# A change to a kernel

A Trainium2 kernel in Tile for eight cores. Each change is traced through the code before it is run; then its result is given, and at the end why.

## The inputs

From the reference program:

~~~python
kernel_name = 'mk_adj_preln_d2_adj_r2_da2dc6'
_drawn_inputs = setup_float32
def setup_float32(seed: int=0):
    np.random.seed(seed)
    _w = jnp.asarray
    def _rec_inputs():
        import jax
        import jax.numpy as jnp
        _gk = jax.random.key(0)
        x = -0.0002037 + 1 * jax.random.normal(jax.random.fold_in(_gk, 1), (5000, 128), jnp.float32)
        _a = jax.random.bernoulli(jax.random.fold_in(_gk, 2), 0.0004, (5000, 5000))
        _a = jnp.logical_or(_a, jnp.swapaxes(_a, -1, -2))
        _a = jnp.logical_or(_a, jnp.eye(5000, dtype=bool))
        _af = _a.astype(jnp.float32)
        adj = _af
        return (x, adj)
    x, adj = _rec_inputs()
    def _L0_gnn_setup():
        import jax, jax.numpy as jnp
        import numpy as np
        N = 5000
        F = 128
        C = 16
        AL = 0.1
        EPS = 1e-12
        key = jax.random.key(0)
        k1, k2, k3, k4 = jax.random.split(key, 4)
        A = (jax.random.uniform(k1, (N, N)) > 0.99).astype(jnp.float32)
        x = jax.random.normal(k2, (N, F), dtype=jnp.float32)
        h0 = jax.random.normal(k3, (N, F), dtype=jnp.float32)
        labels = jax.random.randint(k4, (N,), 0, C)
        y = jax.nn.one_hot(labels, C, dtype=jnp.float32)
        return {'input': x, 'A': A, 'h0': h0, 'y': y}
    _L0_gnn_all = _L0_gnn_setup()
    _L0_gnn_in = {k: v for k, v in _L0_gnn_all.items() if k in ('h0', 'y')}
    del _L0_gnn_all
    def _L1_gnn_setup():
        import jax, jax.numpy as jnp
        import numpy as np
        N = 5000
        NFEAT = 128
        NHID = 128
        key = jax.random.key(0)
        k1, k2, k3, k4 = jax.random.split(key, 4)
        x = jax.random.normal(k1, (N, NFEAT), dtype=jnp.float32)
        adj = jax.random.uniform(k2, (N, N), dtype=jnp.float32)
        stdv = 1.0 / np.sqrt(NHID)
        weight = jax.random.uniform(k3, (2 * NFEAT, NHID), dtype=jnp.float32, minval=-stdv, maxval=stdv)
        bias = jax.random.uniform(k4, (NHID,), dtype=jnp.float32, minval=-stdv, maxval=stdv)
        return {'x': x, 'adj': adj, 'weight': weight, 'bias': bias}
    _L1_gnn_all = _L1_gnn_setup()
    _L1_gnn_in = {k: v for k, v in _L1_gnn_all.items() if k in ('weight', 'bias')}
    del _L1_gnn_all
    return {'x': x, 'adj': adj, 'L0_gnn_h0': _L0_gnn_in['h0'], 'L0_gnn_y': _L0_gnn_in['y'], 'L1_gnn_weight': _L1_gnn_in['weight'], 'L1_gnn_bias': _L1_gnn_in['bias']}
def setup_float32(seed=0):
    import zlib
    import numpy as np
    out = dict(_drawn_inputs(seed))
    spreads = {}
    factors = {'L1_gnn_bias': 3.172}
    for name, (base, spread) in spreads.items():
        noise = np.random.default_rng([zlib.crc32(name.encode()), seed]).standard_normal(out[name].shape)
        drawn = base * np.exp(spread * noise) if base else spread * noise
        out[name] = jnp.asarray(drawn.astype(out[name].dtype))
    for name, factor in factors.items():
        out[name] = (out[name] * factor).astype(out[name].dtype)
    return out
def setup_inputs():
    return {k: jnp.asarray(v).astype(jnp.bfloat16) for k, v in setup_float32(0).items()}
~~~

## The kernel

This version passes the check below.

~~~python
import contextlib
from concourse import mybir, bass
from concourse.expressions import smin
BF = mybir.dt.bfloat16
F32 = mybir.dt.float32
U16 = mybir.dt.uint16
ALU = mybir.AluOpType
ACTF = mybir.ActivationFunctionType
ENG = mybir.EngineType
N = 5000
F = 128
P = 128
NB = 40
NC = 5
NG = NB * NC
GROUPS = [list(range(8))]
LAST = N - P
BATCH = 16
NJ = (NG + BATCH - 1) // BATCH
LOOK = 2
POOL_EV = 8
PAT = "R p f -> S p R f"
def input_shard_spec():
    return {}
def kernel(tc, ins, outs):
    nc = tc.nc
    x, adj, h0, y = ins["x"], ins["adj"], ins["L0_gnn_h0"], ins["L0_gnn_y"]
    w, bias = ins["L1_gnn_weight"], ins["L1_gnn_bias"]
    out = outs[0]
    with contextlib.ExitStack() as es:
        cp = es.enter_context(tc.sbuf_pool(name="const", bufs=1))
        wk = es.enter_context(tc.sbuf_pool(name="work", bufs=2))
        yyp = es.enter_context(tc.psum_pool(name="yyp", bufs=3))
        acp = es.enter_context(tc.psum_pool(name="acp", bufs=2))
        es.enter_context(tc.manual_schedule(engines={ENG.PE, ENG.Activation, ENG.DVE, ENG.Pool, ENG.SP}))
        ynat = cp.tile([P, NB, 16], BF, name="ynat")
        xT = cp.tile([P, NB * P], BF, name="xT")
        AT = cp.tile([P, NG, P], BF, name="AT")
        yown = cp.tile([P, NC, 16], BF, name="yown")
        x39 = cp.tile([P, F], BF, name="x39")
        apad = cp.tile([P, NC, P], BF, name="apad")
        xo = cp.tile([P, NC, F], BF, name="xo")
        ho = cp.tile([P, NC, F], BF, name="ho")
        wsb = cp.tile([P, 2, F], BF, name="wsb")
        bpad = cp.tile([P, F], BF, name="bpad")
        eps = cp.tile([P, 1], F32, name="eps")
        wz = cp.tile([P, 512], BF, name="wz")
        nc.vector.memset(wz[:], 0.0)
        nc.vector.memset(eps[:], 1e-5)
        nc.vector.memset(apad[:], 0.0)
        nc.vector.memset(bpad[:], 0.0)
        nc.scalar.dma_start(out=ynat[:, 0:39, :], in_=y[0:4992, :].rearrange("(b p) c -> p b c", p=P))
        nc.sync.dma_start_transpose(out=xT[:, 0:3072].unsqueeze(1), in_=x[0:3072, :])
        def rows(eng):
            pid = eng.partition_id()
            return eng.snap(pid * 640), eng.snap(smin(pid * 640 + 512, LAST))
        rs, rs4 = rows(nc.sync)
        nc.sync.dma_start_transpose(out=xT[:, 3072:4992].unsqueeze(1), in_=x[3072:4992, :])
        def load_at(t, b0, nb):
            if t == 4:
                src = adj[bass.ds(rs4, P), :]
            else:
                q, e = divmod(t, 2)
                src = adj[bass.ds(rs + 256 * q, 256), :].rearrange("(p two) c -> two p c", two=2)[e]
            nc.sync.dma_start_transpose(out=AT[:, NB * t + b0:NB * t + b0 + nb, :], in_=src[:, b0 * P:(b0 + nb) * P])
        load_at(0, 0, 16)
        load_at(0, 16, 23)
        load_at(1, 0, 39)
        load_at(2, 0, 39)
        load_at(3, 0, 39)
        load_at(4, 0, 24)
        load_at(4, 24, 15)
        warm = cp.tile([P, 1], F32, name="warm")
        nc.scalar.activation(out=warm[:], in_=eps[:], func=ACTF.Sqrt)
        ident = cp.tile([P, P], BF, name="ident")
        cmat = cp.tile([P, P], BF, name="cmat")
        nc.gpsimd.memset(ident[:], 0.0)
        nc.gpsimd.affine_select(out=ident[:], in_=ident[:], compare_op=ALU.not_equal, fill=1.0,
                                base=0, pattern=[[-1, P]], channel_multiplier=1)
        nc.gpsimd.memset(cmat[:], -1.0 / F)
        nc.gpsimd.affine_select(out=cmat[:], in_=cmat[:], compare_op=ALU.not_equal, fill=1.0 - 1.0 / F,
                                base=0, pattern=[[-1, P]], channel_multiplier=1)
        rp, rp4 = rows(nc.gpsimd)
        def load_own(dst, src):
            nc.gpsimd.dma_start(out=dst[:, 0:4, :].rearrange("p (q two) f -> p q (two f)", q=2),
                                in_=src[bass.ds(rp, 512), :].rearrange("(q p two) f -> p q (two f)", q=2, two=2))
            nc.gpsimd.dma_start(out=dst[:, 4, :], in_=src[bass.ds(rp4, P), :])
        load_own(yown, y)
        nc.gpsimd.dma_start(out=ynat[:, 39, :], in_=y[LAST:N, :])
        nc.gpsimd.dma_start(out=x39[:], in_=x[LAST:N, :])
        def load_late():
            for q in range(2):
                nc.gpsimd.dma_start(out=apad[:, 2 * q:2 * q + 2, 120:128],
                                    in_=adj[bass.ds(rp + 256 * q, 256), 4992:5000].rearrange("(p two) c -> p two c", two=2))
            nc.gpsimd.dma_start(out=apad[:, 4, 120:128], in_=adj[bass.ds(rp4, P), 4992:5000])
            load_own(xo, x)
            load_own(ho, h0)
            nc.gpsimd.dma_start(out=wsb[:], in_=w[:, :].rearrange("(k p) f -> p k f", p=P))
            nc.gpsimd.dma_start(out=bpad[0:1, :], in_=bias[:].rearrange("(o f) -> o f", o=1))
        invf = cp.tile([P, 1], BF, name="invf")
        nc.vector.memset(invf[:], 1.0 / F)
        ones = cp.tile([P, P], BF, name="ones")
        nc.vector.memset(ones[:], 1.0)
        ypad = cp.tile([P, 5, 4, 4, 32], BF, name="ypad")
        nc.vector.memset(ypad[:], 0.0)
        yopad = cp.tile([P, NC, 4, 32], BF, name="yopad")
        nc.vector.memset(yopad[:], 0.0)
        wt = yyp.tile([P, 8, P], F32, name="wt", tag="yy")
        for i in range(9):
            nc.tensor.matmul(wt[:, 0:4, :], lhsT=wz[:, 0:P], rhs=wz[:], start=True, stop=True)
        yT = cp.tile([P, 20, P], BF, name="yT")
        yoT = cp.tile([P, NC, P], BF, name="yoT")
        def emit_yprep():
            yn = ynat[:].rearrange("p (k h r) c -> p k h r c", h=2, r=4)
            for g in range(4):
                eng = nc.vector if g < 2 else nc.gpsimd
                eng.tensor_copy(out=ypad[:, :, :, g, 0:16], in_=yn[:, :, g % 2, :, :])
            nc.vector.tensor_copy(out=yopad[:, :, :, 0:16], in_=yown[:].unsqueeze(2).to_broadcast([P, NC, 4, 16]))
            tr0 = yyp.tile([P, 16, P], BF, name="tr0", tag="yy")
            tr1 = yyp.tile([P, 16, P], BF, name="tr1", tag="yy")
            for i in range(8):
                nc.tensor.transpose(tr0[:, i, :], ypad[:, i // 4, i % 4, :, :].rearrange("p g c -> p (g c)"), ident[:])
            for t in range(NC):
                nc.tensor.transpose(tr0[:, 8 + t, :], yopad[:, t, :, :].rearrange("p g c -> p (g c)"), ident[:])
            for i in range(8, 20):
                nc.tensor.transpose(tr1[:, i - 8, :], ypad[:, i // 4, i % 4, :, :].rearrange("p g c -> p (g c)"), ident[:])
            nc.vector.tensor_copy(out=yoT[:], in_=tr0[:, 8:13, :])
            nc.vector.tensor_copy(out=yT[:, 0:8, :], in_=tr0[:, 0:8, :])
            nc.vector.tensor_copy(out=yT[:, 8:20, :], in_=tr1[:, 0:12, :])
        ybs = {}
        def emit_yy(j):
            if j >= NJ:
                return
            n = min(BATCH, NG - BATCH * j)
            tiles = [yyp.tile([P, 8, P], F32, name="yy", tag="yy") for _ in range(n // 8)]
            for r in range(4):
                for g in range(n // 4):
                    G = BATCH * j + 4 * g + r
                    t, b = divmod(G, NB)
                    k = b // 8
                    nc.tensor.matmul(tiles[g // 2][:, 4 * (g % 2) + r, :], lhsT=yT[32 * g:32 * g + 32, 4 * k + r, :],
                                     rhs=yoT[32 * g:32 * g + 32, t, :], start=True, stop=True)
            yb = wk.tile([P, BATCH, P], BF, name="yb", bufs=LOOK + 3)
            nc.scalar.copy(out=yb[:, 0:8, :], in_=tiles[0][:])
            if n > 8:
                e = 8 if j < 4 else POOL_EV
                nc.scalar.copy(out=yb[:, 8:8 + e, :], in_=tiles[1][:, 0:e, :])
                if e < 8:
                    nc.gpsimd.tensor_copy(out=yb[:, 8 + e:16, :], in_=tiles[1][:, e:8, :])
            ybs[j] = yb
        sqT = cp.tile([P, NB * P], BF, name="sqT")
        uall = cp.tile([P, NB, F], BF, name="uall")
        hall = cp.tile([P, NB, F], BF, name="hall")
        rstd = cp.tile([P, NB], F32, name="rstd")
        spss = {}
        def emit_sums(i, b0, b1):
            if b0 not in spss:
                spss[b0] = acp.tile([P, 2, NB], F32, name="sps", tag="acc")
            src = (xT, sqT)[i]
            for b in range(b0, b1):
                nc.tensor.matmul(spss[b0][:, i, b - b0:b - b0 + 1], lhsT=src[:, b * P:(b + 1) * P], rhs=invf[:],
                                 start=True, stop=True)
        def emit_sq(b0, b1):
            nc.vector.tensor_tensor(out=sqT[:, b0 * P:b1 * P], in0=xT[:, b0 * P:b1 * P], in1=xT[:, b0 * P:b1 * P],
                                    op=ALU.mult)
        def emit_rstd(b0, b1):
            n = b1 - b0
            sps = spss[b0]
            st = wk.tile([P, NB], F32, name="st")
            nc.vector.tensor_copy(out=st[:, 0:n], in_=sps[:, 0, 0:n])
            var = wk.tile([P, NB], F32, name="var")
            nc.vector.tensor_tensor(out=var[:, 0:n], in0=st[:, 0:n], in1=st[:, 0:n], op=ALU.mult)
            nc.vector.tensor_tensor(out=var[:, 0:n], in0=sps[:, 1, 0:n], in1=var[:, 0:n], op=ALU.subtract)
            nc.vector.tensor_scalar(out=var[:, 0:n], in0=var[:, 0:n], scalar1=0.0, scalar2=None, op0=ALU.max)
            std = wk.tile([P, NB], F32, name="std")
            nc.scalar.activation(out=std[:, 0:n], in_=var[:, 0:n], func=ACTF.Sqrt, bias=eps[:])
            nc.vector.reciprocal(out=rstd[:, b0:b1], in_=std[:, 0:n])
        def emit_center(k):
            cps = yyp.tile([P, 8, F], F32, name="cps", tag="yy")
            for r in range(8):
                nc.tensor.matmul(cps[:, r, :], lhsT=xT[:, (k + r) * P:(k + r + 1) * P], rhs=cmat[:], start=True, stop=True)
            nc.scalar.activation(out=uall[:, k:k + 8, :], in_=cps[:], func=ACTF.Relu)
        def emit_scale(eng, k):
            eng.tensor_tensor(out=hall[:, k:k + 8, :], in0=uall[:, k:k + 8, :],
                              in1=rstd[:, k:k + 8].unsqueeze(2).to_broadcast([P, 8, F]), op=ALU.mult)
        emit_sq(0, 24)
        for k in (0, 8, 16):
            emit_center(k)
        emit_sums(0, 0, 24)
        emit_sums(1, 0, 24)
        emit_yprep()
        load_late()
        emit_rstd(0, 24)
        emit_yy(0)
        for k in (0, 8, 16):
            emit_scale(nc.gpsimd, k)
        pa = acp.tile([P, NC + 1, P], BF, name="pa", tag="acc")
        nc.tensor.transpose(pa[:, NC, :], x39[:], ident[:])
        nc.vector.tensor_copy(out=xT[:, 4992:5120], in_=pa[:, NC, :])
        emit_sq(24, 40)
        emit_center(24)
        emit_center(32)
        emit_sums(0, 24, 40)
        emit_sums(1, 24, 40)
        emit_rstd(24, 40)
        emit_yy(1)
        emit_scale(nc.gpsimd, 24)
        emit_scale(nc.gpsimd, 32)
        xb = cp.tile([P, NC, F], F32, name="xb")
        x1 = cp.tile([P, NC, F], F32, name="x1")
        uTA = [cp.tile([P, 2 * P], BF, name=f"uT{q}") for q in range(2)]
        uTB = cp.tile([P, P], BF, name="uTB")
        gA = cp.tile([P, 4, F], BF, name="gA")
        gB = cp.tile([P, F], BF, name="gB")
        accs = {}
        Ws = {}
        def split(j):
            n = min(BATCH, NG - BATCH * j)
            return n, (n if j < 3 or j > 10 else 9)
        def emit_mult_pool(j):
            if j >= NJ:
                return
            n, d = split(j)
            W = wk.tile([P, BATCH, P], BF, name="W", bufs=4)
            Ws[j] = W
            if d < n:
                G = BATCH * j
                nc.gpsimd.tensor_tensor(out=W[:, d:n, :], in0=ybs[j][:, d:n, :], in1=AT[:, G + d:G + n, :], op=ALU.mult)
        def emit_mult(j):
            n, d = split(j)
            W = Ws.pop(j)
            WA = wk.tile([P, BATCH, P], BF, name="WA", bufs=3)
            yb = ybs.pop(j)
            G = BATCH * j
            nc.vector.tensor_tensor(out=W[:, 0:d, :], in0=yb[:, 0:d, :], in1=AT[:, G:G + d, :], op=ALU.mult)
            nc.vector.tensor_single_scalar(out=WA[:, 0:n, :].bitcast(U16), in_=W[:, 0:n, :].bitcast(U16), scalar=0x7FFF,
                                           op=ALU.bitwise_and)
            return W, WA
        def emit_wh(j, W, WA):
            n = min(BATCH, NG - BATCH * j)
            for r in range(n):
                t, b = divmod(BATCH * j + r, NB)
                if b == 0:
                    accs[t] = acp.tile([P, 512], F32, name="acc", tag="acc")
                acc = accs[t]
                nc.tensor.matmul(acc[:, 0:F], lhsT=W[:, r, :], rhs=hall[:, b, :], start=(b == 0), stop=(b == NB - 1),
                                 skip_group_check=True)
                nc.tensor.matmul(acc[:, F:F + 1], lhsT=WA[:, r, :], rhs=ones[:, 0:1], start=False, stop=(b == NB - 1),
                                 skip_group_check=True)
        mvs = {}
        us = {}
        def emit_x1(t):
            acc = accs[t]
            l1 = wk.tile([P, 1], F32, name="l1")
            nc.vector.tensor_scalar(out=l1[:], in0=acc[:, F:F + 1], scalar1=1e-12, scalar2=1.0 / 0.9, op0=ALU.max, op1=ALU.mult)
            rl = wk.tile([P, 1], F32, name="rl")
            nc.vector.reciprocal(out=rl[:], in_=l1[:])
            nc.vector.scalar_tensor_tensor(out=x1[:, t, :], in0=acc[:, 0:F], scalar=rl[:], in1=xb[:, t, :],
                                           op0=ALU.mult, op1=ALU.add)
            bs = wk.tile([P, 6], F32, name="bs")
            nc.vector.bn_stats(out=bs[:], in_=x1[:, t, :])
            mv = wk.tile([P, 2], F32, name="mv")
            nc.vector.bn_aggr(out=mv[:], in_=bs[:])
            sd = wk.tile([P, 1], F32, name="sd")
            nc.scalar.activation(out=sd[:], in_=mv[:, 1:2], func=ACTF.Sqrt, bias=eps[:])
            mvs[t] = (mv, sd)
        def emit_u(t):
            mv, sd = mvs.pop(t)
            rd = wk.tile([P, 1], F32, name="rd")
            nc.vector.reciprocal(out=rd[:], in_=sd[:])
            u = wk.tile([P, F], BF, name="u")
            nc.vector.tensor_scalar(out=u[:], in0=x1[:, t, :], scalar1=mv[:, 0:1], scalar2=rd[:], op0=ALU.subtract, op1=ALU.mult)
            us[t] = u
        def emit_uT(t):
            u = us.pop(t)
            ups = accs[t][:, 192:256].bitcast(BF)
            nc.tensor.transpose(ups, u[:], ident[:])
            if t < 4:
                q, e = divmod(t, 2)
                dst = uTA[q][:].rearrange("k (p two) -> k two p", two=2)[:, e, :]
            else:
                dst = uTB[:]
            nc.scalar.activation(out=dst, in_=ups, func=ACTF.Relu)
        def emit_g(t):
            gps = accs[t][:, 256:512]
            if t == 4:
                nc.tensor.matmul(gps[:, 0:F], lhsT=uTB[:], rhs=wsb[:, 1, :], start=True, stop=True)
                nc.vector.tensor_copy(out=gB[:], in_=gps[:, 0:F])
            else:
                q = t // 2
                for e in range(2):
                    nc.tensor.matmul(gps[:, e * F:(e + 1) * F], lhsT=uTA[q][:, e * P:(e + 1) * P], rhs=wsb[:, 1, :],
                                     start=True, stop=True)
                nc.scalar.copy(out=gA[:, 2 * q:2 * q + 2, :].rearrange("p e f -> p (e f)"), in_=gps)
        endj = [(NB * t + NB - 1) // BATCH for t in range(NC)]
        prev = None
        emit_mult_pool(0)
        for j in range(NJ + 1):
            for t in (1, 3):
                if j == endj[t] + 4:
                    emit_g(t)
            emit_yy(j + LOOK)
            for t in range(4):
                if j == endj[t] + 3:
                    emit_u(t)
            emit_mult_pool(j + 1)
            ww = emit_mult(j) if j < NJ else None
            if j == 1:
                for t in range(NC):
                    nc.tensor.transpose(pa[:, t, :], apad[:, t, :], ident[:])
                nc.vector.tensor_copy(out=AT[:].rearrange("p (t b) i -> p t b i", t=NC)[:, :, 39, :], in_=pa[:, 0:NC, :])
                nc.vector.scalar_tensor_tensor(out=xb[:], in0=ho[:], scalar=0.1, in1=xo[:], op0=ALU.mult, op1=ALU.add)
            for t in range(4):
                if j == endj[t] + 2:
                    emit_x1(t)
            if prev is not None:
                emit_wh(j - 1, *prev)
            for t in range(4):
                if j == endj[t] + 3:
                    emit_uT(t)
            prev = ww
        emit_x1(4)
        gallA = cp.tile([P, 8, 4 * F], BF, name="gallA")
        gallB = cp.tile([P, 8, F], BF, name="gallB")
        fin = [cp.tile([P, 2, F], BF, name=f"fin{q}") for q in range(3)]
        oall = [cp.tile([P, 8, 2 * F], BF, name=f"oall{q}") for q in range(2)] + [cp.tile([P, 8, F], BF, name="oall2")]
        shared = [gallA[:], gallB[:], oall[0][:], oall[1][:], oall[2][:]]
        with tc.collective(replica_groups=GROUPS, shared_outs=shared, sems=5) as cc:
            sem = cc.sems
            cc.remote_dma_broadcast_einops(gallA[:], gA[:].rearrange("p t f -> p (t f)"), remote_sem=sem[0], repeat=PAT)
            emit_u(4)
            emit_uT(4)
            emit_g(4)
            cc.remote_dma_broadcast_einops(gallB[:], gB[:], remote_sem=sem[1], repeat=PAT)
            cc.wait_inc(sem[0], 16, acquire=[gallA[:]])
            cc.wait_inc(sem[1], 16, acquire=[gallB[:]])
            ac2 = [yyp.tile([P, 2, 512], F32, name="ac2", tag="yy") for _ in range(3)]
            def a2(t):
                q, e = divmod(t, 2)
                return ac2[q][:, e, 0:F]
            for t in range(NC):
                nc.tensor.matmul(a2(t), lhsT=ones[:], rhs=bpad[:], start=True, stop=False)
                if t < 4:
                    q, e = divmod(t, 2)
                    ust = uTA[q][:].rearrange("k (p two) -> k two p", two=2)[:, e, :]
                else:
                    ust = uTB[:]
                nc.tensor.matmul(a2(t), lhsT=ust, rhs=wsb[:, 0, :], start=False, stop=False)
            def bulk(t):
                for c in range(8):
                    for k in range(4):
                        nc.tensor.matmul(a2(t), lhsT=AT[:, NB * t + 5 * c + k, :], rhs=gallA[:, c, k * F:(k + 1) * F],
                                         start=False, stop=False)
            def rest(t):
                for c in range(8):
                    nc.tensor.matmul(a2(t), lhsT=AT[:, NB * t + 5 * c + 4, :], rhs=gallB[:, c, :], start=False, stop=(c == 7))
            def finish(t):
                q, e = divmod(t, 2)
                nc.vector.scalar_tensor_tensor(out=fin[q][:, e, :], in0=a2(t), scalar=0.0, in1=x1[:, t, :],
                                               op0=ALU.max, op1=ALU.add)
            def send(q):
                src = fin[q][:].rearrange("p e f -> p (e f)") if q < 2 else fin[2][:, 0, :]
                cc.remote_dma_broadcast_einops(oall[q][:], src, remote_sem=sem[2 + q], repeat=PAT)
            bulk(0)
            bulk(1)
            rest(0)
            finish(0)
            rest(1)
            finish(1)
            send(0)
            for t in range(2, NC):
                bulk(t)
                rest(t)
                finish(t)
                if t == 3:
                    send(1)
            send(2)
            for q in range(3):
                cc.wait_inc(sem[2 + q], 16, acquire=[oall[q][:]])
        o = out[0:4480, :].rearrange("(c r) f -> r c f", r=640)
        for q in range(2):
            nc.sync.dma_start(out=o[256 * q:256 * q + 256].rearrange("(p two) c f -> p c two f", two=2),
                              in_=oall[q][:, 0:7, :].rearrange("p c (two f) -> p c two f", two=2))
            nc.scalar.dma_start(out=out[4480 + 256 * q:4736 + 256 * q, :].rearrange("(p two) f -> p two f", two=2),
                                in_=oall[q][:, 7, :].rearrange("p (two f) -> p two f", two=2))
        nc.sync.dma_start(out=o[512:640].rearrange("p c f -> p c f"), in_=oall[2][:, 0:7, :])
        nc.scalar.dma_start(out=out[4992:5000, :], in_=oall[2][120:128, 7, :])
~~~

## The check

Each version is built for the chip and then run in the instruction-level simulator with its race detector on. The run must end, and the outputs must be finite and agree with the reference within bounds. A version can fail by a data race, a semaphore race, a deadlock, NaN or inf, wrong values, a read of memory that it has not written, or a refusal by the build. The simulator fills memory that was never written with NaN and refuses most reads of bytes that still belong to an earlier tile. Tile gives a tile its slot at its first write; tiles of one tag take their slots in the order in which the code first writes them, while other ready work may be reordered; a deadlock over slots is found when the kernel is built.

## Change 1, to the kernel above

~~~diff
--- before.py
+++ after.py
@@ -18,7 +18,6 @@
 BATCH = 16
 NJ = (NG + BATCH - 1) // BATCH
 LOOK = 2
-POOL_EV = 8
 PAT = "R p f -> S p R f"
 def input_shard_spec():
     return {}
@@ -88,11 +87,11 @@
         load_own(yown, y)
         nc.gpsimd.dma_start(out=ynat[:, 39, :], in_=y[LAST:N, :])
         nc.gpsimd.dma_start(out=x39[:], in_=x[LAST:N, :])
+        for q in range(2):
+            nc.gpsimd.dma_start(out=apad[:, 2 * q:2 * q + 2, 120:128],
+                                in_=adj[bass.ds(rp + 256 * q, 256), 4992:5000].rearrange("(p two) c -> p two c", two=2))
+        nc.gpsimd.dma_start(out=apad[:, 4, 120:128], in_=adj[bass.ds(rp4, P), 4992:5000])
         def load_late():
-            for q in range(2):
-                nc.gpsimd.dma_start(out=apad[:, 2 * q:2 * q + 2, 120:128],
-                                    in_=adj[bass.ds(rp + 256 * q, 256), 4992:5000].rearrange("(p two) c -> p two c", two=2))
-            nc.gpsimd.dma_start(out=apad[:, 4, 120:128], in_=adj[bass.ds(rp4, P), 4992:5000])
             load_own(xo, x)
             load_own(ho, h0)
             nc.gpsimd.dma_start(out=wsb[:], in_=w[:, :].rearrange("(k p) f -> p k f", p=P))
@@ -124,12 +123,16 @@
                 nc.tensor.transpose(tr0[:, 8 + t, :], yopad[:, t, :, :].rearrange("p g c -> p (g c)"), ident[:])
             for i in range(8, 20):
                 nc.tensor.transpose(tr1[:, i - 8, :], ypad[:, i // 4, i % 4, :, :].rearrange("p g c -> p (g c)"), ident[:])
+            return tr0, tr1
+        def emit_yT(tr0, tr1):
             nc.vector.tensor_copy(out=yoT[:], in_=tr0[:, 8:13, :])
             nc.vector.tensor_copy(out=yT[:, 0:8, :], in_=tr0[:, 0:8, :])
             nc.vector.tensor_copy(out=yT[:, 8:20, :], in_=tr1[:, 0:12, :])
         ybs = {}
-        def emit_yy(j):
+        def emit_yy(j, mid=()):
             if j >= NJ:
+                for f in mid:
+                    f()
                 return
             n = min(BATCH, NG - BATCH * j)
             tiles = [yyp.tile([P, 8, P], F32, name="yy", tag="yy") for _ in range(n // 8)]
@@ -142,11 +145,10 @@
                                      rhs=yoT[32 * g:32 * g + 32, t, :], start=True, stop=True)
             yb = wk.tile([P, BATCH, P], BF, name="yb", bufs=LOOK + 3)
             nc.scalar.copy(out=yb[:, 0:8, :], in_=tiles[0][:])
+            for f in mid:
+                f()
             if n > 8:
-                e = 8 if j < 4 else POOL_EV
-                nc.scalar.copy(out=yb[:, 8:8 + e, :], in_=tiles[1][:, 0:e, :])
-                if e < 8:
-                    nc.gpsimd.tensor_copy(out=yb[:, 8 + e:16, :], in_=tiles[1][:, e:8, :])
+                nc.scalar.copy(out=yb[:, 8:16, :], in_=tiles[1][:])
             ybs[j] = yb
         sqT = cp.tile([P, NB * P], BF, name="sqT")
         uall = cp.tile([P, NB, F], BF, name="uall")
@@ -188,22 +190,26 @@
             emit_center(k)
         emit_sums(0, 0, 24)
         emit_sums(1, 0, 24)
-        emit_yprep()
-        load_late()
+        trs = emit_yprep()
         emit_rstd(0, 24)
-        emit_yy(0)
+        emit_yT(*trs)
         for k in (0, 8, 16):
             emit_scale(nc.gpsimd, k)
+        emit_yy(0)
         pa = acp.tile([P, NC + 1, P], BF, name="pa", tag="acc")
         nc.tensor.transpose(pa[:, NC, :], x39[:], ident[:])
+        for t in range(NC):
+            nc.tensor.transpose(pa[:, t, :], apad[:, t, :], ident[:])
         nc.vector.tensor_copy(out=xT[:, 4992:5120], in_=pa[:, NC, :])
+        nc.vector.tensor_copy(out=AT[:].rearrange("p (t b) i -> p t b i", t=NC)[:, :, 39, :], in_=pa[:, 0:NC, :])
         emit_sq(24, 40)
+        emit_yy(1)
+        emit_sums(0, 24, 40)
+        emit_sums(1, 24, 40)
         emit_center(24)
         emit_center(32)
-        emit_sums(0, 24, 40)
-        emit_sums(1, 24, 40)
         emit_rstd(24, 40)
-        emit_yy(1)
+        load_late()
         emit_scale(nc.gpsimd, 24)
         emit_scale(nc.gpsimd, 32)
         xb = cp.tile([P, NC, F], F32, name="xb")
@@ -213,32 +219,33 @@
         gA = cp.tile([P, 4, F], BF, name="gA")
         gB = cp.tile([P, F], BF, name="gB")
         accs = {}
-        Ws = {}
+        Ws, WAs = {}, {}
         def split(j):
             n = min(BATCH, NG - BATCH * j)
-            return n, (n if j < 3 or j > 10 else 9)
+            return n, (n if j < 3 or j > 10 else 10)
         def emit_mult_pool(j):
             if j >= NJ:
                 return
             n, d = split(j)
-            W = wk.tile([P, BATCH, P], BF, name="W", bufs=4)
+            W = wk.tile([P, BATCH, P], BF, name="W", bufs=5)
             Ws[j] = W
             if d < n:
                 G = BATCH * j
                 nc.gpsimd.tensor_tensor(out=W[:, d:n, :], in0=ybs[j][:, d:n, :], in1=AT[:, G + d:G + n, :], op=ALU.mult)
         def emit_mult(j):
             n, d = split(j)
-            W = Ws.pop(j)
+            G = BATCH * j
+            nc.vector.tensor_tensor(out=Ws[j][:, 0:d, :], in0=ybs.pop(j)[:, 0:d, :], in1=AT[:, G:G + d, :], op=ALU.mult)
+        def emit_abs(j):
+            n, d = split(j)
             WA = wk.tile([P, BATCH, P], BF, name="WA", bufs=3)
-            yb = ybs.pop(j)
-            G = BATCH * j
-            nc.vector.tensor_tensor(out=W[:, 0:d, :], in0=yb[:, 0:d, :], in1=AT[:, G:G + d, :], op=ALU.mult)
-            nc.vector.tensor_single_scalar(out=WA[:, 0:n, :].bitcast(U16), in_=W[:, 0:n, :].bitcast(U16), scalar=0x7FFF,
+            nc.vector.tensor_single_scalar(out=WA[:, 0:n, :].bitcast(U16), in_=Ws[j][:, 0:n, :].bitcast(U16), scalar=0x7FFF,
                                            op=ALU.bitwise_and)
-            return W, WA
-        def emit_wh(j, W, WA):
+            WAs[j] = WA
+        def emit_wh(j, r0=0, r1=BATCH):
             n = min(BATCH, NG - BATCH * j)
-            for r in range(n):
+            W, WA = Ws[j], WAs[j]
+            for r in range(r0, min(r1, n)):
                 t, b = divmod(BATCH * j + r, NB)
                 if b == 0:
                     accs[t] = acp.tile([P, 512], F32, name="acc", tag="acc")
@@ -247,8 +254,7 @@
                                  skip_group_check=True)
                 nc.tensor.matmul(acc[:, F:F + 1], lhsT=WA[:, r, :], rhs=ones[:, 0:1], start=False, stop=(b == NB - 1),
                                  skip_group_check=True)
-        mvs = {}
-        us = {}
+        l1s, bss, mvs, sds, us = {}, {}, {}, {}, {}
         def emit_x1(t):
             acc = accs[t]
             l1 = wk.tile([P, 1], F32, name="l1")
@@ -257,69 +263,81 @@
             nc.vector.reciprocal(out=rl[:], in_=l1[:])
             nc.vector.scalar_tensor_tensor(out=x1[:, t, :], in0=acc[:, 0:F], scalar=rl[:], in1=xb[:, t, :],
                                            op0=ALU.mult, op1=ALU.add)
+        def emit_bn(t):
             bs = wk.tile([P, 6], F32, name="bs")
             nc.vector.bn_stats(out=bs[:], in_=x1[:, t, :])
             mv = wk.tile([P, 2], F32, name="mv")
             nc.vector.bn_aggr(out=mv[:], in_=bs[:])
+            mvs[t] = mv
+        def emit_sqrt(t):
             sd = wk.tile([P, 1], F32, name="sd")
-            nc.scalar.activation(out=sd[:], in_=mv[:, 1:2], func=ACTF.Sqrt, bias=eps[:])
-            mvs[t] = (mv, sd)
+            nc.scalar.activation(out=sd[:], in_=mvs[t][:, 1:2], func=ACTF.Sqrt, bias=eps[:])
+            sds[t] = sd
         def emit_u(t):
-            mv, sd = mvs.pop(t)
             rd = wk.tile([P, 1], F32, name="rd")
-            nc.vector.reciprocal(out=rd[:], in_=sd[:])
+            nc.vector.reciprocal(out=rd[:], in_=sds[t][:])
             u = wk.tile([P, F], BF, name="u")
-            nc.vector.tensor_scalar(out=u[:], in0=x1[:, t, :], scalar1=mv[:, 0:1], scalar2=rd[:], op0=ALU.subtract, op1=ALU.mult)
+            nc.vector.tensor_scalar(out=u[:], in0=x1[:, t, :], scalar1=mvs[t][:, 0:1], scalar2=rd[:], op0=ALU.subtract,
+                                    op1=ALU.mult)
             us[t] = u
         def emit_uT(t):
-            u = us.pop(t)
-            ups = accs[t][:, 192:256].bitcast(BF)
-            nc.tensor.transpose(ups, u[:], ident[:])
+            nc.tensor.transpose(accs[t][:, 192:256].bitcast(BF), us[t][:], ident[:])
+        def emit_relu(t):
             if t < 4:
                 q, e = divmod(t, 2)
                 dst = uTA[q][:].rearrange("k (p two) -> k two p", two=2)[:, e, :]
             else:
                 dst = uTB[:]
-            nc.scalar.activation(out=dst, in_=ups, func=ACTF.Relu)
-        def emit_g(t):
-            gps = accs[t][:, 256:512]
-            if t == 4:
-                nc.tensor.matmul(gps[:, 0:F], lhsT=uTB[:], rhs=wsb[:, 1, :], start=True, stop=True)
-                nc.vector.tensor_copy(out=gB[:], in_=gps[:, 0:F])
+            nc.vector.tensor_scalar(out=dst, in0=accs[t][:, 192:256].bitcast(BF), scalar1=0.0, scalar2=None, op0=ALU.max)
+        def emit_g(q):
+            gps = yyp.tile([P, 2, F], F32, name="gps", tag="yy")
+            if q == 2:
+                nc.tensor.matmul(gps[:, 0, :], lhsT=uTB[:], rhs=wsb[:, 1, :], start=True, stop=True)
+                nc.scalar.copy(out=gB[:], in_=gps[:, 0, :])
             else:
-                q = t // 2
                 for e in range(2):
-                    nc.tensor.matmul(gps[:, e * F:(e + 1) * F], lhsT=uTA[q][:, e * P:(e + 1) * P], rhs=wsb[:, 1, :],
+                    nc.tensor.matmul(gps[:, e, :], lhsT=uTA[q][:, e * P:(e + 1) * P], rhs=wsb[:, 1, :],
                                      start=True, stop=True)
-                nc.scalar.copy(out=gA[:, 2 * q:2 * q + 2, :].rearrange("p e f -> p (e f)"), in_=gps)
-        endj = [(NB * t + NB - 1) // BATCH for t in range(NC)]
-        prev = None
+                nc.scalar.copy(out=gA[:, 2 * q:2 * q + 2, :], in_=gps[:])
+        plan = {}
+        for t in range(4):
+            e = (NB * t + NB - 1) // BATCH
+            if t % 2 == 0:
+                links = [("B", 2, emit_x1), ("A", 3, emit_bn), ("S", 3, emit_sqrt), ("B", 3, emit_u), ("T", 3, emit_uT),
+                         ("A", 4, emit_relu)]
+            else:
+                links = [("A", 3, emit_x1), ("B", 3, emit_bn), ("S", 4, emit_sqrt), ("A", 4, emit_u), ("P", 4, emit_uT),
+                         ("B", 4, emit_relu)]
+            for slot, off, f in links:
+                plan.setdefault((slot, e + off), []).append((f, t))
+        def run(slot, j):
+            for f, t in plan.get((slot, j), []):
+                f(t)
         emit_mult_pool(0)
         for j in range(NJ + 1):
-            for t in (1, 3):
-                if j == endj[t] + 4:
-                    emit_g(t)
-            emit_yy(j + LOOK)
-            for t in range(4):
-                if j == endj[t] + 3:
-                    emit_u(t)
             emit_mult_pool(j + 1)
-            ww = emit_mult(j) if j < NJ else None
+            early = any(f is emit_bn for f, t in plan.get(("A", j), []))
+            if not early:
+                emit_yy(j + LOOK, mid=[lambda: run("S", j)])
+            if j < NJ:
+                emit_mult(j)
             if j == 1:
-                for t in range(NC):
-                    nc.tensor.transpose(pa[:, t, :], apad[:, t, :], ident[:])
-                nc.vector.tensor_copy(out=AT[:].rearrange("p (t b) i -> p t b i", t=NC)[:, :, 39, :], in_=pa[:, 0:NC, :])
                 nc.vector.scalar_tensor_tensor(out=xb[:], in0=ho[:], scalar=0.1, in1=xo[:], op0=ALU.mult, op1=ALU.add)
-            for t in range(4):
-                if j == endj[t] + 2:
-                    emit_x1(t)
-            if prev is not None:
-                emit_wh(j - 1, *prev)
-            for t in range(4):
-                if j == endj[t] + 3:
-                    emit_uT(t)
-            prev = ww
+            run("A", j)
+            if early:
+                emit_yy(j + LOOK, mid=[lambda: run("S", j)])
+            if j > 0:
+                emit_abs(j - 1)
+            run("B", j)
+            run("P", j)
+            if j > 0:
+                emit_wh(j - 1)
+            run("T", j)
+            if j == NJ - 1:
+                emit_g(0)
         emit_x1(4)
+        emit_bn(4)
+        emit_g(1)
         gallA = cp.tile([P, 8, 4 * F], BF, name="gallA")
         gallB = cp.tile([P, 8, F], BF, name="gallB")
         fin = [cp.tile([P, 2, F], BF, name=f"fin{q}") for q in range(3)]
@@ -328,9 +346,11 @@
         with tc.collective(replica_groups=GROUPS, shared_outs=shared, sems=5) as cc:
             sem = cc.sems
             cc.remote_dma_broadcast_einops(gallA[:], gA[:].rearrange("p t f -> p (t f)"), remote_sem=sem[0], repeat=PAT)
+            emit_sqrt(4)
             emit_u(4)
             emit_uT(4)
-            emit_g(4)
+            emit_relu(4)
+            emit_g(2)
             cc.remote_dma_broadcast_einops(gallB[:], gB[:], remote_sem=sem[1], repeat=PAT)
             cc.wait_inc(sem[0], 16, acquire=[gallA[:]])
             cc.wait_inc(sem[1], 16, acquire=[gallB[:]])
~~~

### Trace

1. The diff, hunk by hunk.
 - `POOL_EV` goes, and with it the Pool branch of the `yb` evacuation (PSUM tag "yy").
 - Three `apad` DMAs move from `load_late` to the early Pool queue.
 - `emit_yprep` returns `tr0`, `tr1`; `emit_yT` copies them.
 - `emit_yy` gains `mid` and copies `yb[:, 8:16, :]` on ACT.
 - Prologue: `emit_yT` follows `emit_rstd(0, 24)`; the `pa` transposes and the copy to block 39 of `AT` come early; `emit_yy(1)` and the sums precede the centers; `load_late()` moves down.
 - `split` gives 10 to DVE; "W" gets 5 buffers; `emit_abs` splits off; `emit_wh` reads `Ws`, `WAs`.
 - The tail chain per row tile splits into `emit_x1`, `emit_bn`, `emit_sqrt`, `emit_u`, `emit_uT`, `emit_relu`; `emit_g` uses a "yy" tile.
 - `plan` and `run` place the links in slots S, A, B, P, T; the loop body is reordered.
 - Collective part: `emit_sqrt(4)`, `emit_relu(4)`, `emit_g(2)`.

2. Early `apad` loads. Does anything write `apad` after the DMA? `nc.vector.memset(apad[:], 0.0)` is emitted first, and Tile orders the DMA write behind it. `rp` and `rp4` exist at that point. The five transposes `pa[:, t, :], apad[:, t, :]` follow in code. This closes.

3. "yy" slots in the prologue, two banks each, three slots: wt s0, cps0 s1, cps8 s2, cps16 s0, tr0 s1, tr1 s2, yy0 s0 and s1, yy1 s2 and s0, cps24 s1, cps32 s2. Does an in-order queue block? yy0's second tile needs the `tr0` copies, which sit on DVE behind `emit_rstd(0, 24)`. That needs the ACT Sqrt, which stands behind only three Relus, and PE's sums, which precede the transposes. yy1 waits on the `tr1` copy and on `yb[:, 0:8, :]` of yy0, both emitted earlier. No cycle.

4. "acc" slots, two of one bank each: sps(0), pa, sps(24), acc0, acc1, and so on. sps(24) waits for the DVE reads in `emit_rstd(0, 24)`, already emitted. `emit_sums(0, 24, 40)` reads block 39 of `xT`, written by `nc.vector.tensor_copy(out=xT[:, 4992:5120], ...)` ahead of it. Block 39 of `AT` is written before every `emit_mult`; the DMA transposes cover blocks 0 to 38 only. This closes too.

5. "W", "WA", "yb". `emit_mult_pool(3)` writes W3 at j=2 before DVE writes W2, so the first writes run W0, W1, W3, W2, W4. W5 is first written at j=4 and takes W0's slot, whose last reader is `emit_wh(0)` at j=1. W8 at j=7 takes W3's slot, last read at j=4. WA has three buffers with one live at a time. `yb` for j+2 takes the slot of j-3. No block is found. At j=12, n is 8 and `emit_abs(12)` at j=13 covers `0:8`.

6. The loop body's emission order is: `emit_mult_pool`, `emit_yy` with S (if not early), `emit_mult`, `run("A", j)`, `emit_yy` with S (if early), `emit_abs(j - 1)`, `run("B", j)`, `run("P", j)`, `emit_wh(j - 1)`, `run("T", j)`. The ends e are 2, 4, 7, 9 for t = 0 to 3.

7. Even tiles, t=0: x1 in B at j=4, after `emit_wh(2)` at j=3. At j=5: bn in A, so `early` holds and the S slot comes after A; Sqrt reads a written `mvs[0]`; u in B, uT in T. At j=6: relu in A. Does acc2 find a slot? Its first write is G=80, in `emit_wh(5)` at j=6, after relu(0) in A. The order is right. For t=2 the same links fall at j=9, 10 and 11.

8. Odd tiles, t=1: x1 in A at j=7, bn in B at j=7, Sqrt in S at j=8, u in A at j=8. Then come `("P", 4, emit_uT)` and `("B", 4, emit_relu)`, both at j=8. By step 6 `run("B", j)` stands before `run("P", j)`. Is the relu therefore emitted before the transpose that feeds it? Yes: at j=8 the code emits `emit_relu(1)`, which reads `accs[1][:, 192:256].bitcast(BF)`, and only then `emit_uT(1)`, which writes those columns.

9. Does an earlier write cover these bytes under the name acc1? `emit_wh` writes `acc[:, 0:F]` and `acc[:, F:F + 1]`, columns 0 to 128, bytes 0 to 515. The range read is bytes 768 to 1023. `emit_g` no longer touches acc. Nothing writes them in acc1 before j=8. In the rotation of step 4, acc1 follows sps(24) and sps(0), each `[P, 2, NB]` fp32, 320 bytes, so the bytes were never written in that bank. If acc1 had pa's slot instead, the bytes would hold pa's transposes, 1536 bytes, another tile's data. Either way the DVE read is of bytes that acc1 does not own by a write.

10. Can Tile reverse the pair? Dependencies follow code order: a read followed by a write is a write-after-read, so the transpose waits for the relu. `manual_schedule` lists PE, DVE and the others, so each queue keeps code order as well. The Trainium skill's PSUM page says the `first_mm` flag clears only status bits and not data, so no matmul of the group initialises columns 192 to 255.

11. The same order recurs for t=3: e=9, and u, relu and uT fall at j=13. acc3 follows acc1 in its slot, whose columns 192 to 255 were by then written by the late transpose of acc1. There the read meets an earlier tile's bytes, which the simulator refuses outright. So even if the first read only delivered NaN, the second is a foreign read.

12. Remaining places. `emit_g(0)` at j=12 reads `uTA[0]`, formally written at j=6 and j=8. `emit_g(1)` follows j=13. The DVE relu takes one PSUM input in bf16 at an aligned address and writes SBUF, which the skill's PSUM page allows. For t=4 the calls run Sqrt, u, uT, relu, g, in the right order. `emit_g` copies from a "yy" tile on ACT, whose earlier users are evacuated. No further fault appears.

13. Weighing. The read in `emit_relu(1)` ahead of its producer is certain on every schedule, since code order fixes it, and it comes before any output. The forecast is a read of unwritten, or foreign, PSUM at j=8; NaN carried onward is the lesser alternative name for the same fault.

Verdict before the run: it reads memory that it has not written, or goes out of bounds (chance of passing: 3 in 100).

### Result

The version read memory that it had not written, or went out of bounds.

~~~text
concourse.bass_interp.WorkerFailure: Worker process crashed during simulation: 1 (exit code 1), 2 (exit code 1), 3 (exit code 1), 4 (exit code 1), 5 (exit code 1), 6 (exit code 1), 7 (exit code 1), 8 (exit code 1)
Worker 1 raised RuntimeError: Attempt to read data for psum tensor acc_620 (id: 25) accessed memory that's uninitialized
(The other workers' errors are in this exception's `raised`, and on stderr.)
~~~

## Trying a fix

Step 8 found it. The PSUM tensor `acc_620` in worker 1's message is likely `accs[1]`: `emit_relu(1)` reads columns 192 to 255 before `emit_uT(1)` writes them. The slot order must supply P before B; one swap also mends t=3 at j=13.

~~~diff
--- before.py
+++ after.py
@@ -329,6 +329,6 @@
             if j > 0:
                 emit_abs(j - 1)
+            run("P", j)
             run("B", j)
-            run("P", j)
             if j > 0:
                 emit_wh(j - 1)
~~~

Only the odd tiles use P, so at j=8 and j=13 the order becomes u, transpose, relu, and the even tiles keep theirs. The relu still precedes `emit_wh(7)`, where acc3 takes acc1's slot. DVE now waits for a PE transpose that needs only u and earlier evacuations, so no cycle appears. Slots and sizes stay unchanged. The remaining risk is a fault that the early stop hid, in the tail or the collective part. Chance of passing: 91 in 100.

The patched version passed the check.

The run confirms the swap: no unwritten or foreign read appears, and nothing hidden shows in the tail or the collective part; the patched version was not run on a chip. It cures the fault for t=1 and t=3 and keeps the split links. DVE may now wait for the transpose before the Relu, an order the data needs. Putting `emit_uT` in slot A after `emit_u` would be another place, untested.

## Why change 1 failed

Tile derives dependencies from the order in which the code emits the accesses, so a producer must be emitted before its reader. Before the change one helper protected these lines: `emit_uT` issued the transpose and then the Relu.

A chip would be harmed (not run): stale PSUM would enter `uTA`, then `gA` and the result. The Trainium skill's PSUM page says that data persists across executes.

The trace in hindsight. The forecast was right. Step 8 decided it, and step 9 showed that no earlier write covers the bytes; the word "uninitialized" agrees with its first slot reading, that of never-written bytes.

Step 3 is false in "behind only three Relus": the `warm` Sqrt and the `ynat` `dma_start` also precede that Sqrt on ACT. The conclusion of no cycle stands.

Step 5's "one live at a time" holds only in code order: at run time DVE may fill the next `WA` while PE still reads the previous one, up to the three buffers.

Step 11's second fault at j = 13 for t = 3 was never reached in the failing run.

To carry over. When a fused helper is split into links placed by a slot table, check for each producer and its reader that the producer's trip comes first or, in the same trip, that the loop calls the producer first.
